# A change to a kernel

A Trainium2 kernel in Tile. Each change is traced through the code before it is run; then its result is given, and at the end why.

## The inputs

From the reference program:

~~~python
kernel_name = 'mk_hybrid_d1_jaxref_r8_64bb93'
~~~

The reference program's inputs, by name, type and shape:

~~~text
L0_attn_a_x: float32 [8, 512, 128]
L0_attn_a_Wq: float32 [128, 128]
L0_attn_a_Wk: float32 [128, 128]
L0_attn_a_Wv: float32 [128, 128]
L0_attn_a_Wb: float32 [16, 128]
L0_attn_a_Wo: float32 [128, 128]
L0_attn_a_conv_q: float32 [128, 4]
L0_attn_a_conv_k: float32 [128, 4]
L0_attn_a_conv_v: float32 [128, 4]
L0_attn_a_o_norm_w: float32 [8]
L0_attn_b_Wq: float32 [128, 128]
L0_attn_b_Wk: float32 [128, 128]
L0_attn_b_Wv: float32 [128, 128]
L0_attn_b_Wo: float32 [128, 128]
L0_attn_b_bo: float32 [128]
L0_ffn_Wg: float32 [128, 8]
L0_ffn_W1: float32 [8, 128, 256]
L0_ffn_W2: float32 [8, 256, 128]
~~~

## The kernel

This version passes the check below. Parts that the changes do not touch are left out, as marked.

~~~python
from contextlib import ExitStack
import concourse.bass as bass
import concourse.tile as tile
from concourse import mybir
from concourse.masks import make_identity
from concourse._compat import with_exitstack
F32 = mybir.dt.float32
BF16 = mybir.dt.bfloat16
I32 = mybir.dt.int32
AF = mybir.ActivationFunctionType
ALU = mybir.AluOpType
AX = mybir.AxisListType
PSUM = bass.MemoryType.PSUM
DRAM = bass.MemoryType.DRAM
P = 128
NH = 16
HD = 8
NB = 8
CH = 64
HB = 4
NE = 8
NF = 256
NBK = 15
V1 = HD + 1
TK = 4
SUB = 4
LANES = 4
LEAD = 4
WTS = 4
GENERAL = 5
SETS = 3
AHEAD = 8
# ... lines 33 to 35 left out
ATT_A_EPS = 1e-6
# ... lines 37 to 39 left out
class Event:
    at = None
class Weaver:
# ... lines 43 to 45 left out
        self.now, self.on, self.lag = 0.0, None, 0.0
        self.live = []
        self.rank = 0
    def took(self, engine, us, lag=0.1, table=None, lands=0.0):
        start = max(self.clock.get(engine, 0.0), self.now if engine == self.on else self.seen())
        if table and table != self.table:
            self.table = table
            start += 1.3
        self.clock[engine] = start + us
        self.now, self.on, self.lag = start + us + lands, engine, lag
    def seen(self):
        return self.now + self.lag
    def goes_on(self, at):
        if at > self.seen():
            self.now, self.on, self.lag = at, None, 0.0
    def spawn(self, stream, rank=None):
        ended = Event()
        def run():
            yield from stream
            ended.at = self.seen()
        state = self.now, self.on, self.lag
        self.live.append([state, self.rank if rank is None else rank, run(), None])
        return ended
# ... lines 69 to 92 left out
class Slots:
    def __init__(self, weaver, pool, shape, key, n, held=None):
        self.weaver, self.pool, self.shape, self.key, self.held = weaver, pool, shape, key, held
        self.free = [(0.0, i) for i in range(n)]
        self.freed = Event()
        self.taken = {}
    def take(self, name):
        while not self.free:
            yield self.freed
        at, i = min(self.free)
        self.free.remove((at, i))
        self.weaver.goes_on(at)
        if self.held:
            t = self.held[i]
        else:
            t = self.pool.tile(self.shape, F32, tag=f"{self.key}{i}", name=f"{self.key}_{name}")
        self.taken[id(t)] = t, i
        return t
    def give(self, t):
        _, i = self.taken.pop(id(t))
        self.free.append((self.weaver.seen(), i))
        self.freed.at = self.weaver.seen()
        self.freed = Event()
class Timed:
    def __init__(self, weaver, engine, key):
        self.weaver, self.engine, self.key = weaver, engine, key
# ... lines 119 to 169 left out
):
    nc = tc.nc
    B, T, D = x.shape
    NCH = T // CH
    ND = NH * HD
    const = ctx.enter_context(tc.tile_pool(name="const", bufs=1))
    dram = ctx.enter_context(tc.tile_pool(name="dram", bufs=2, space=DRAM))
    xp = ctx.enter_context(tc.tile_pool(name="xp", bufs=LEAD + 2))
    work = ctx.enter_context(tc.tile_pool(name="work", bufs=1))
    small = ctx.enter_context(tc.tile_pool(name="small", bufs=1))
    pair = ctx.enter_context(tc.tile_pool(name="pair", bufs=2))
    slots = ctx.enter_context(tc.tile_pool(name="slots", bufs=1))
    ps = ctx.enter_context(tc.tile_pool(name="ps", bufs=1, space=PSUM))
    factors = ps.tile([P, 2, 2, SUB, TK, HD], F32, name="factors")
    weaver = Weaver()
    spawn = weaver.spawn
    pe = Timed(weaver, nc.tensor, "PE")
# ... lines 187 to 189 left out
    sp = Timed(weaver, nc.sync, "SP")
# ... lines 191 to 198 left out
    wg = const.tile([P, NE + 1], F32, name="wg")
    nc.scalar.dma_start(wg[:, 0:NE], f_wg)
    nc.vector.memset(wg[:, NE:], 1.0 / D)
    w12 = dram.tile([NE, P, 2 * NF], F32, name="w12", bufs=1)
    wb = const.tile([P, 3 * D], F32, name="wb")
    wob = const.tile([P, D], F32, name="wob")
    bob = const.tile([P, D], F32, name="bob")
# ... lines 206 to 210 left out
    nc.vector.tensor_scalar(woa, woa, onw, None, ALU.mult)
# ... lines 212 to 217 left out
    hmask = const.tile([P, ND + NH], F32, name="hmask")
    nc.gpsimd.memset(hmask, 1.0)
    for lo, w in ((0, HD), (ND, 1)):
        hm = hmask[:, lo : lo + NH * w].rearrange("p (h e) -> p h e", e=w)
        nc.gpsimd.affine_select(
            out=hm, in_=hm, compare_op=ALU.is_ge, fill=0.0, base=0,
            pattern=[[-HD, NH], [0, w]], channel_multiplier=1,
        )
        nc.gpsimd.affine_select(
            out=hm, in_=hm, compare_op=ALU.is_ge, fill=0.0, base=HD - 1,
            pattern=[[HD, NH], [0, w]], channel_multiplier=-1,
# ... lines 229 to 232 left out
    earlier = const.tile([P, P], BF16, name="earlier")
# ... lines 234 to 236 left out
    helds = [const.tile([P, HB + 1, NE], BF16, name=f"held_{i}") for i in range(SETS)]
    rows_by_expert = [
        [dram.tile([NBK * P, D], F32, name=f"{way}_{i}", bufs=1) for way in ("there", "back")]
        for i in range(SETS)
    ]
    def blocks(rows):
        return rows.rearrange("(i p) d -> p i d", p=P)
    mhalf = const.tile([P, HB], F32, name="mhalf")
    nc.gpsimd.memset(mhalf, -0.5)
    wc = const.tile([P, 3, 4, D], F32, name="wc")
    late = const.tile([P, NB, 3], F32, name="late")
    nc.gpsimd.memset(late, 0.0)
    sbd = const.tile([P, NB, ND + NH], F32, name="sbd")
# ... lines 250 to 267 stand in the diff
        )
        nc.gpsimd.memset(ones, 1.0)
        nc.gpsimd.memset(below, 0.0)
        for e in range(1, NE + 1):
            nc.gpsimd.memset(below[:, e, 0:e], 1.0)
        for i in range(NBK):
# ... lines 274 to 313 stand in the diff
            yield "PE"
            pe.transpose(pt[:, 0:P], wa[:, s * D : (s + 1) * D], ident)
            wT = yield from ys.take(f"wT_{s}")
            wT4 = wT.rearrange("p b t -> p (b t)").rearrange("p (k d) -> p k d", k=4)
            for k in range(4):
                yield "DVE"
                dve.tensor_scalar(wT4[:, k], pt[:, 0:P], cw[:, s, k : k + 1], None, ALU.mult)
            banks.give(pt)
            pt = yield from banks.take(f"wc_{s}")
            yield "PE"
            for k in range(4):
                pe.transpose(pt[:, k * P : (k + 1) * P], wT4[:, k], ident)
            yield "ACT"
            act.copy(wc[:, s].rearrange("p k d -> p (k d)"), pt)
            banks.give(pt)
            ys.give(wT)
    def centred(w, n, name):
        pt = yield from banks.take(f"cw_{name}")
        yield "PE"
        pe.matmul(pt[:, 0:n], centre, w, start=True, stop=True)
        yield "ACT"
        act.copy(w, pt[:, 0:n])
        banks.give(pt)
    xts = {}
    done = {}
    def fired(*key):
        return done.setdefault(key, Event())
    def fire(*key):
        fired(*key).at = weaver.seen()
    def all_of(events):
        for e in events:
            yield e
    def layer_norm(xt, name, tag):
        st = small.tile([P, HB, 6], F32, tag="st" + tag, name=f"st_{name}")
        mv = small.tile([P, HB, 2], F32, tag="mv" + tag, name=f"mv_{name}")
        for j in range(HB):
            yield "DVE"
            dve.bn_stats(st[:, j, :], xt[:, j, :])
            dve.bn_aggr(mv[:, j, :], st[:, j, :])
        rs = small.tile([P, 2, HB], F32, tag="rs" + tag, name=f"rs_{name}")
        yield "POOL"
        pool.tensor_scalar(rs[:, 0], mv[:, :, 1], LN_EPS, None, ALU.add)
# ... lines 356 to 359 left out
        xn = work.tile([P, HB, D], F32, tag="xn" + tag, name=f"xn_{name}")
# ... lines 361 to 367 left out
    def inverse_deviation(xt, mean, name, tag):
# ... lines 369 to 377 left out
        dve.tensor_tensor(rs, rs, ss, ALU.add)
        yield "POOL"
        pool.tensor_scalar(rs, rs, LN_EPS, None, ALU.add)
        pool.tensor_tensor(rs, rs, mhalf, ALU.pow)
        weaver.took("POOL", 0.8)
        return rs
    def transposed(src, dst, name, n=HB):
        pt = yield from banks.take(f"pt_{name}")
        yield "PE"
# ... lines 387 to 389 left out
        act.copy(dst[:, 0 : n * P], pt[:, 0 : n * P])
        banks.give(pt)
    def in_units(dram, c, i):
        return dram[:, c * CH : (c + 1) * CH, :].rearrange("(j i) t d -> i t j d", i=2)[i]
    NS = CH // TK
    ready = {}
    resident = []
    def prepare(c):
        n = f"a{c}"
        scr = dram.tile([3, NB, NH * HD, CH], F32, tag="scr", name=f"scr_{c}")
        scb = dram.tile([NB, NH, CH], F32, tag="scb", name=f"scb_{c}")
        xt = xp.tile([P, HB, D], F32, tag="x", name=f"x_{n}")
        xts[c] = xt
        yield "SP"
        for i in range(2):
            sp.dma_start(xt[i * CH : (i + 1) * CH], in_units(x, c, i))
        xn = yield from layer_norm(xt, n, "a")
        xnT = work.tile([P, NB, CH + 3], F32, tag="xnTa", name=f"xnT_{n}")
        pt = yield from banks.take(f"pt_{n}")
        yield "PE"
        for j in range(HB):
            pe.transpose(pt[:, j * P : (j + 1) * P], xn[:, j, :], ident)
        yield "ACT"
        act.copy(xnT[:, :, 0:3], late)
        act.copy(xnT[:, :, 3:], pt.rearrange("p (b t) -> p b t", b=NB))
        banks.give(pt)
        if c + 1 < NCH:
            yield "ACT"
            act.copy(late, xnT[:, :, CH:])
        qk = pair.tile([P, 2, HD, CH], F32, tag="qk", name=f"qk_{c}", bufs=1)
# ... lines 420 to 426 stand in the diff
            bt = yield from ys.take(f"bt_{n}")
            yield "PE"
            pe.matmul(pb[:NH, :], wa[:, 3 * D :], xnT[:, :, 3:], start=True, stop=True)
            yield "exp"
            act.activation(
                bt[:NH], pb[:NH, :].rearrange("p (b t) -> p b t", b=NB), AF.Tanh, scale=0.5
            )
            banks.give(pb)
            yield "SP"
            sp.dma_start(scb.rearrange("b h t -> h b t"), bt[:NH])
            ys.give(bt)
# ... lines 438 to 443 stand in the diff
                pe.matmul(
                    pp, wc[:, s, k, :], xnT[:, :, k : k + CH], start=(k == 0), stop=(k == 3)
                )
            y = yield from ys.take(f"{n}_{s}")
            yield "silu"
            act.activation(y, pp.rearrange("p (b t) -> p b t", b=NB), AF.Silu)
            banks.give(pp)
            yield "SP"
            sp.dma_start(scr[s].rearrange("b c t -> c b t"), y)
            ys.give(y)
            yield "SP"
            sp.dma_start(
                qk[:, s] if s < 2 else vv, scr[s].rearrange("b (h d) t -> (b h) d t", d=HD)
# ... lines 457 to 475 stand in the diff
        yield "DVE"
# ... lines 477 to 490 stand in the diff
            br.unsqueeze(1).to_broadcast([P, HD, CH]), ALU.mult,
        )
        steps = "p (s i) d -> p s i d"
# ... lines 494 to 502 stand in the diff
        yield "DVE"
        dve.tensor_reduce(kk[:, 0:NP], pr, AX.X, ALU.add)
        yield "DVE"
        dve.tensor_tensor(
            w01, W2[:, :, 0, :], kk[:, 0:NP].unsqueeze(2).to_broadcast([P, NP, 2 * HD]), ALU.mult
# ... lines 508 to 514 stand in the diff
                pr[:, :, i], k4[:, :, 0:2, :],
                W4[:, :, 2 + i, 0:HD].unsqueeze(2).to_broadcast([P, NS, 2, HD]), ALU.mult,
            )
# ... lines 518 to 539 stand in the diff
            yield "DVE"
            dve.tensor_reduce(qks, pq, AX.X, ALU.add)
        products = spawn(of_q())
# ... lines 543 to 550 stand in the diff
            if c >= LEAD + 2:
                yield fired("out", c - LEAD - 2)
# ... lines 553 to 569 stand in the diff
            weaver.now -= 2.6
        weaver.now += 8.0
        yield from all_of([spawn(centred(flat[e][:, 0:NF], NF, f"w1_{e}")) for e in range(NE)])
        resident.extend(flat)
        fire("resident")
    oTs = {}
    def projections(c, g, Wp):
        pj = yield from pjs.take(f"{c}_{g}")
        Wk = factors[:, g % 2, 0]
        def values():
            yield "ACT"
            act.copy(Wk, Wp[:, g * SUB : (g + 1) * SUB, :, 0:HD])
            yield "ACT"
            act.copy(pj[:, :, :, :, HD], Wp[:, g * SUB : (g + 1) * SUB, :, HD:])
        return pj, Wk, spawn(values(), -50)
    def recurring():
        after = yield from sts.take("0_0")
        nc.vector.memset(after[:, 0, TK], 0.0)
        for c in range(NCH):
            yield 10 * c - 5
            yield fired("ready", c)
# ... lines 591 to 597 stand in the diff
            next_pj, next_Wk, next_values = yield from projections(c, 0, Wp)
            for g in range(NS // SUB):
                s0 = g * SUB
                st = after
                last = c + 1 == NCH and g + 1 == NS // SUB
                if not last:
                    after = yield from sts.take(f"{c}_{g + 1}")
                pj = next_pj
                yield next_values
                Wk = next_Wk
                vg = factors[:, g % 2, 1]
                if g + 1 < NS // SUB:
                    next_pj, next_Wk, next_values = yield from projections(c, g + 1, Wp)
                for s in range(SUB):
                    S = st[:, s, TK]
                    yield "DVE"
                    dve.tensor_tensor(
                        pj[:, s, :, :, 0:HD],
                        S.unsqueeze(1).to_broadcast([P, TK, HD, HD]),
                        Wk[:, s].unsqueeze(2).to_broadcast([P, TK, HD, HD]),
                        ALU.mult,
                    )
                    yield "DVE"
                    dve.tensor_reduce(vg[:, s], pj[:, s], AX.X, ALU.add)
                    yield "DVE"
                    dve.tensor_tensor(
                        st[:, s, 0:TK],
                        vg[:, s].unsqueeze(3).to_broadcast([P, TK, HD, HD]),
                        knp[:, s0 + s].unsqueeze(2).to_broadcast([P, TK, HD, HD]),
                        ALU.mult,
                    )
                    terms = st[:, s].rearrange("p i m d -> p m d i")
                    yield "DVE"
                    if s + 1 < SUB or last:
                        dve.tensor_reduce(st[:, s + 1, TK], terms, AX.X, ALU.add)
                    else:
# ... lines 634 to 647 stand in the diff
                            yield "POOL"
                            pool.tensor_tensor(
                                po[:, j], st[:, i : i + SUB, TK],
                                qnp[:, s0 : s0 + SUB, 2 * i + j, :].unsqueeze(2)
                                .to_broadcast([P, SUB, HD, HD]),
                                ALU.mult,
                            )
                        yield "DVE"
                        dve.tensor_reduce(
                            op[:, s0 : s0 + SUB, 2 * i : 2 * i + 2, :]
                            .rearrange("p s j m -> p j s m"),
# ... lines 659 to 674 stand in the diff
            qk[:, 0:2].rearrange("p i s -> p s i").unsqueeze(3).to_broadcast([P, NS, 2, HD]),
            ALU.mult,
        )
# ... lines 678 to 683 stand in the diff
        yield "ACT"
        act.activation(so, o, AF.Square)
        rms = pair.tile([P, CH], F32, tag="rms", name=f"rms_{c}", bufs=1)
        yield "DVE"
        dve.tensor_reduce(rms, so, AX.X, ALU.add)
        dve.scalar_tensor_tensor(rms, nrm[:, 0], ATT_A_EPS * HD * HD, rms, ALU.mult, ALU.add)
        yield "sqrt"
        act.activation(rms, rms, AF.Sqrt, scale=1.0 / HD)
        yield "DVE"
        dve.reciprocal(rms, rms)
        on = pair.tile([P, HD, CH], F32, tag="so", name=f"on_{c}", bufs=1)
# ... lines 695 to 704 stand in the diff
        fire("delta", c)
    def all_experts(xt, xnT, wk, hots, name, tag, m_):
        cb = small.tile([P, HB, NE], F32, tag="base" + tag, name=f"cb_{name}")
        yield "DVE"
        dve.tensor_tensor(
            hots, hots, wk.unsqueeze(3).to_broadcast([P, 2, HB, NE]), ALU.mult
        )
        dve.tensor_tensor(
            cb, hots[:, 0], hots[:, 1], ALU.add
        )
        scaled = {}
        scw = dram.tile([NE, HB * P], F32, tag="scw", name=f"scw_{name}")
        def spread():
            pt = yield from banks.take(f"pw_{name}")
            yield "PE"
            pe.transpose(pt[0 : HB * NE, 0:P], cb.rearrange("p b e -> p (b e)"), ident)
            cT = small.tile([HB * NE, P], F32, tag="cT", name=f"cT_{name}", bufs=2)
            yield "ACT"
            act.copy(cT, pt[0 : HB * NE, 0:P])
            banks.give(pt)
            yield "SP"
            for b in range(HB):
                sp.dma_start(
                    scw[:, b * P : (b + 1) * P], cT[b * NE : (b + 1) * NE]
                )
                last = weaver.now
                weaver.now -= 2.6
            weaver.now = last
        def expert(e):
            if e < 2:
                xs = yield from m_.take(f"xs_{name}_{e}")
                yield "POOL"
                pool.tensor_tensor(xs, xt, cb[:, :, e : e + 1].to_broadcast([P, HB, D]), ALU.mult)
                xsT = yield from wts.take(f"xsT_{name}_{e}")
                yield from transposed(xs, xsT, f"{name}_{e}")
                m_.give(xs)
            else:
                yield spreading
                xsT = yield from wts.take(f"xsT_{name}_{e}")
                yield "SP"
                sp.dma_start(xsT, scw[e : e + 1].to_broadcast([P, HB * P]))
                yield "POOL"
# ... lines 747 to 750 left out
        py = yield from long_banks.take(f"py_{name}")
        summed = None
        for i in range(2 * NE):
# ... lines 754 to 756 left out
            ph = yield from banks.take(f"ph_{name}_{i}")
            hT = yield from hTs.take(f"{name}_{i}")
# ... lines 759 to 776 left out
            summed = spawn(second())
# ... lines 778 to 791 left out
    def moe(xt, name, tag):
# ... lines 793 to 797 left out
        xd, yd = rows_by_expert[own]
        held, m_ = helds[own], ms[own]
# ... lines 800 to 806 left out
        shape = [P, HB, NE]
# ... lines 808 to 894 left out
        up = small.tile([P, NE], F32, tag="up" + tag, name=f"up_{name}")
# ... lines 896 to 912 left out
        rows = small.tile([P, 2 * HB], I32, tag="rows" + tag, name=f"rows_{name}")
        loaded, turns = {}, {}
        def weights():
# ... lines 916 to 925 left out
            for i in range(NBK):
# ... lines 927 to 929 left out
                wt = yield from wts.take(f"{name}_{i}")
                yield "SP"
                now = weaver.now
# ... lines 933 to 940 left out
        for k in range(2):
            for at in range(HB):
                yield fired("weighed", name, k, at)
                yield "POOL"
                sent = pool.indirect_dma_start(
                    out=xd,
                    out_offset=bass.IndirectOffsetOnAxis(ap=rows[:, k * HB + at : k * HB + at + 1], axis=0),
# ... lines 948 to 957 left out
        weaver.now = there
        xsTs_ = {}
        def sorted_rows(g):
# ... lines 961 to 964 left out
            xsT = yield from xsTs.take(f"{name}_{g}")
# ... lines 966 to 970 left out
        for g in range(0, NBK, 4):
            n = min(4, NBK - g)
            yield turned[g]
            xsT = xsTs_[g]
            py = yield from long_banks.take(f"py_{name}_{g}")
            def pair_of(h, m):
                for j in range(m):
                    yield fired("loaded", name, g + h + j)
                ph = yield from banks.take(f"ph_{name}_{g}_{h}")
                yield "PE"
                for j in range(m):
                    for f in range(2):
                        at = (2 * j + f) * P
                        pe.matmul(
                            ph[:, at : at + P], loaded[g + h + j][:, f * P : (f + 1) * P],
                            xsT[:, (h + j) * P : (h + j + 1) * P], start=True, stop=True,
                        )
                hT = yield from hTs.take(f"{name}_{g}_{h}")
                yield "ACT"
                act.activation(hT[:, 0 : 2 * m * P], ph[:, 0 : 2 * m * P], AF.Relu)
                banks.give(ph)
                yield "PE"
                for j in range(m):
                    for f in range(2):
                        at = (2 * j + f) * P
                        pe.matmul(
                            py[:, (h + j) * P : (h + j + 1) * P], hT[:, at : at + P],
                            loaded[g + h + j][:, NF + f * D : NF + (f + 1) * D],
                            start=(f == 0), stop=(f == 1),
                        )
                hTs.give(hT)
                for j in range(m):
                    wts.give(loaded[g + h + j])
                    ahead[own].give(turns[g + h + j])
            pairs = [spawn(pair_of(h, min(2, n - h))) for h in range(0, n, 2)]
            yield from all_of(pairs)
            xsTs.give(xsT)
            if g + 8 < NBK:
                turned[g + 8] = spawn(sorted_rows(g + 8))
            def put(g=g, n=n, py=py):
                yb = yield from ybs.take(f"{name}_{g}")
                yield "ACT"
                act.copy(yb[:, 0:n, :], py[:, 0 : n * P].rearrange("p (b d) -> p b d", b=n))
                long_banks.give(py)
                yield "SP"
                sp.dma_start(blocks(yd)[:, g : g + n, :], yb[:, 0:n, :])
                ybs.give(yb)
# ... lines 1018 to 1033 stand in the diff
        yield "PE"
        for j in range(HB):
            pe.matmul(po[:, j * D : (j + 1) * D], lhsT[:, j], w, start=True, stop=True)
        yield "DVE"
        dve.tensor_tensor(xt, xt, po.rearrange("p (b d) -> p b d", b=HB), ALU.add)
        banks.give(po)
    def attend(c, j, xnT, rs, nrs, att):
        n = f"b{c}_{j}"
        ph = yield from phs.take(n)
        v1 = yield from vs.take(n)
        mn = yield from mns.take(n)
        pp = yield from banks.take(f"pp_{n}")
        yield "PE"
        pe.matmul(pp[:, 0 : 3 * D], xnT[:, j * P : (j + 1) * P], wb, start=True, stop=True)
        yield "ACT"
        act.activation(mn, pp[:, 0 : 2 * D], AF.Relu, scale=nrs[:, j : j + 1])
        act.activation(pp[:, 0 : 2 * D], pp[:, 0 : 2 * D], AF.Relu, scale=rs[:, j : j + 1])
        yield "exp"
        act.activation(mn, mn, AF.Exp, scale=-1.0)
        act.mul(v1[:, 0:ND], pp[:, 2 * D : 3 * D], rs[:, j : j + 1])
        yield "DVE"
        dve.tensor_tensor(ph, pp[:, 0 : 2 * D], mn, ALU.add)
        banks.give(pp)
        mns.give(mn)
        kv = yield from kvs.take(n)
        yield "POOL"
        pool.tensor_tensor(
            kv,
            ph[:, D:].rearrange("p (h d) -> p h d", d=HD).unsqueeze(2)
            .to_broadcast([P, NH, HD, HD]),
            v1[:, 0:ND].rearrange("p (h e) -> p h e", e=HD).unsqueeze(3)
            .to_broadcast([P, NH, HD, HD]),
            ALU.mult,
        )
        kvf = kv.rearrange("p h e d -> p (h e d)")
        qs = yield from qss.take(n)
        q = ph[:, 0:D].rearrange("p (h d) -> p h d", d=HD)
        nh = NH // 2
        def by_q(g):
            pc = yield from banks.take(f"pc_{n}_{g}")
            yield "PE"
# ... lines 1075 to 1092 left out
        both = [spawn(by_q(g)) for g in range(2)]
        multiplied = both + [spawn(by_q_itself())]
        if c > 0:
            qT = yield from qTs.take(n)
            turned = spawn(turn())
        yield from all_of(both)
        kvs.give(kv)
        yield from all_of(multiplied)
        nd = yield from nds.take(n)
        yield "DVE"
        dve.tensor_reduce(nd, qs.rearrange("p (m d) -> p m d", d=HD), AX.X, ALU.add)
        qss.give(qs)
        dn = yield from dns.take(n)
        if c > 0:
            yield turned
            yield fired("state", c - 1, j)
            pS = yield from banks.take(f"pS_{n}")
            yield "PE"
            for i in range(2):
                pe.matmul(
                    pS[i * CH : (i + 1) * CH, 0 : ND + NH], qT[:, i * CH : (i + 1) * CH],
                    sbd[:, 2 * j + i, :], start=True, stop=True,
                )
            qTs.give(qT)
            yield "DVE"
            dve.scalar_tensor_tensor(
                dn, nd[:, ND:], ATT_B_EPS, pS[:, ND : ND + NH], ALU.add, ALU.add
            )
            dve.tensor_tensor(nd[:, 0:ND], nd[:, 0:ND], pS[:, 0:ND], ALU.add)
            banks.give(pS)
        else:
            yield "DVE"
            dve.scalar_tensor_tensor(dn, nd[:, ND:], ATT_B_EPS, nd[:, ND:], ALU.add, ALU.max)
        yield "DVE"
        dve.reciprocal(dn, dn)
        dve.tensor_tensor(
            att[:, j, :].rearrange("p (h d) -> p h d", d=HD),
            nd[:, 0:ND].rearrange("p (h d) -> p h d", d=HD),
            dn.unsqueeze(2).to_broadcast([P, NH, HD]), ALU.mult,
        )
        nds.give(nd)
# ... lines 1134 to 1159 stand in the diff
        spawn(keep())
    def linear_attention(c, xt, tag):
        n = f"b{c}"
        xnT_ = yield from xns.take(f"xnT_{n}")
        xnT = xnT_.rearrange("p b d -> p (b d)")
        yield from transposed(xt, xnT, n)
        pm = yield from banks.take(f"pm_{n}")
        yield "PE"
        for j in range(HB):
            pe.matmul(
                pm[:, j : j + 1], xnT[:, j * P : (j + 1) * P], wg[:, NE:], start=True, stop=True
            )
        mean = small.tile([P, HB], F32, tag="mean" + tag, name=f"mean_{n}")
        yield "DVE"
        dve.tensor_copy(mean, pm[:, 0:HB])
        banks.give(pm)
        rs = yield from inverse_deviation(xt, mean, n, tag)
        nrs = small.tile([P, HB], F32, tag="nrs" + tag, name=f"nrs_{n}")
        yield "DVE"
        dve.tensor_scalar(nrs, rs, -1.0, None, ALU.mult)
        def biased():
            yield "POOL"
            pool.tensor_tensor(xt, xt, bob.unsqueeze(1).to_broadcast([P, HB, D]), ALU.add)
        bias = spawn(biased())
        att = yield from xns.take(f"att_{n}")
        yield from all_of([spawn(attend(c, j, xnT, rs, nrs, att)) for j in range(HB)])
        yield from transposed(att, xnT, f"t_{n}")
        xns.give(att)
        yield bias
        yield from add_projected(xt, xnT_, wob, n)
        xns.give(xnT_)
    def layers(lane):
        for c in range(lane, NCH, LANES):
            tag = "ABCD"[lane]
            yield 10 * c
            yield fired("delta", c)
            xt = xts[c]
            yield from add_projected(xt, oTs[c], woa, f"a{c}")
            fire("added", c)
            yield from moe(xt, f"f{c}", tag)
            yield from linear_attention(c, xt, tag)
# ... lines 1201 to 1212 left out
def kernel(**inputs):
# ... lines 1214 to 1235 left out
    for name, v in laid.items():
        v = _np.ascontiguousarray(v)
        arrays[f"in_{name}_dram"] = v
        args.append(nc.dram_tensor(f"in_{name}_dram", v.shape, _mybir.dt.from_np(v.dtype), kind="ExternalInput").ap())
    for i, (shape, dtype) in enumerate(_OUTS):
        dt = _mybir.dt.from_np(_np.dtype(dtype))
        args.append(nc.dram_tensor(f"out_{i}_dram", shape, dt, kind="ExternalOutput").ap())
# ... lines 1243 to 1246 left out
~~~

## The check

Each version is built for the chip and then run in the instruction-level simulator with its race detector on. The run must end, and the outputs must be finite and agree with the reference within bounds. A version can fail by a data race, a semaphore race, a deadlock, NaN or inf, wrong values, a read of memory that it has not written, or a refusal by the build. The simulator fills memory that was never written with NaN and refuses most reads of bytes that still belong to an earlier tile. Tile gives a tile its slot at its first write; tiles of one tag take their slots in the order in which the code first writes them, while other ready work may be reordered; a deadlock over slots is found when the kernel is built. The race detector takes semaphore waits and drains, with what follows from them, as order. Queue order serves between TensorE's matmuls and transposes, except in the row-tile case below; on another engine it does not order a compute instruction's write after an earlier compute instruction's read, whatever the distance. It also counts as data races, when nothing orders them, two engines on one PSUM bank and 32-partition quadrant, reads included; two matmuls from different row tiles of one tiling mode into one bank and quadrant; and two Pool instructions in which different Q7 cores both read or both write the same 16 partitions, the cores being counted from each operand's start partition. A wait on an engine's compute instruction covers its earlier compute instructions. Most reads of SBUF or PSUM bytes last written under another tensor's name are refused, padding included.

## Change 1, to the kernel above

~~~diff
--- before.py
+++ after.py
@@ -250,18 +250,41 @@
     v1s = [const.tile([P, ND + NH], F32, name=f"v1_{i}") for i in range(3)]
     for i in range(3):
         nc.gpsimd.memset(v1s[i][:, ND:], 1.0)
-    def load_later_weights():
-        for half in range(2):
-            es = slice(half * NE // 2, (half + 1) * NE // 2)
-            nc.scalar.dma_start(w12[es, :, 0:NF], f_w1[es])
-            for f in range(2):
-                nc.scalar.dma_start(
-                    w12[es, :, NF + f * D : NF + (f + 1) * D], f_w2[es, f * P : (f + 1) * P, :]
-                )
-        nc.scalar.dma_start(wb, b_wT)
-        nc.scalar.dma_start(wob, b_woT)
-        nc.scalar.dma_start(bob, b_bo.to_broadcast([P, D]))
-        nc.gpsimd.memset(earlier, 1.0)
+    def held_in(n, shape, key, pool_=slots):
+        return Slots(weaver, pool_, shape, key, n)
+    banks = held_in(GENERAL, [P, 512], "s", ps)
+    long_banks = held_in(7 - GENERAL, [P, 512], "y", ps)
+    ys = held_in(4, [P, NB, CH], "y")
+    sts = held_in(2, [P, SUB + 1, TK + 1, HD, HD], "st")
+    pjs = held_in(2, [P, SUB, TK, HD, V1], "pj")
+    pos = held_in(2, [P, 2, SUB, HD, HD], "po")
+    mns = held_in(2, [P, 2 * D], "mn")
+    phs = held_in(3, [P, 2 * D], "ph")
+    vs = Slots(weaver, None, None, "v", 3, v1s)
+    kvs = held_in(2, [P, NH, HD, HD], "kv")
+    qss = held_in(1, [P, (NH + 2) * HD * HD], "qs")
+    qTs = held_in(2, [P, P], "qT")
+    nds = held_in(2, [P, ND + NH], "nd")
+    dns = held_in(2, [P, NH], "dn")
+    ups = held_in(1, [P, 2, ND + NH], "up")
+    xsTs = held_in(3, [P, HB * P], "xsT")
+    hTs = held_in(3, [P, HB * P], "hT")
+    ybs = held_in(2, [P, HB, D], "yb")
+    xns = held_in(LANES + 1, [P, HB, D], "xn")
+    ms = [held_in(3, [P, HB, D], f"m{i}") for i in range(SETS)]
+    wts = held_in(SETS * WTS, [P, 2 * NF], "wt")
+    ahead = [Slots(weaver, None, None, "ahead", AHEAD, list(range(AHEAD))) for _ in range(SETS)]
+    sets = Slots(weaver, None, None, "set", SETS, list(range(SETS)))
+    def loading_later_weights():
+        for w, by in ((wb, b_wT), (wob, b_woT), (bob, b_bo.to_broadcast([P, D]))):
+            yield "SP"
+            sp.dma_start(w, by)
+        fire("wb")
+        zero = yield from ms[0].take("zero")
+        yield "POOL"
+        pool.memset(zero, 0.0)
+        yield "POOL"
+        pool.memset(earlier, 1.0)
         nc.gpsimd.affine_select(
             out=earlier, in_=earlier, compare_op=ALU.is_gt, fill=0.0, base=0, pattern=[[1, P]],
             channel_multiplier=-1,
@@ -274,40 +297,23 @@
             nc.gpsimd.memset(first[:, i, :], float(P * i))
         for held in helds:
             nc.gpsimd.memset(held[:, HB, :], 0.0)
-        zero = slots.tile([P, 4 * D], F32, tag="m00", name="zero")
-        nc.gpsimd.memset(zero, 0.0)
+        for half in range(2):
+            es = slice(half * NE // 2, (half + 1) * NE // 2)
+            for to, by in [(slice(0, NF), f_w1[es])] + [
+                (slice(NF + f * D, NF + (f + 1) * D), f_w2[es, f * P : (f + 1) * P, :])
+                for f in range(2)
+            ]:
+                yield "SP"
+                sp.dma_start(w12[es, :, to], by)
+                weaver.took("SP", 1.5)
         for xd, _ in rows_by_expert:
             for g in range(0, NBK, 4):
                 n = min(4, NBK - g)
-                nc.scalar.dma_start(
-                    blocks(xd)[:, g : g + n, :],
-                    zero[:, 0 : n * D].rearrange("p (i d) -> p i d", i=n),
-                )
-    def held_in(n, shape, key, pool_=slots):
-        return Slots(weaver, pool_, shape, key, n)
-    banks = held_in(GENERAL, [P, 512], "s", ps)
-    long_banks = held_in(7 - GENERAL, [P, 512], "y", ps)
-    ys = held_in(2, [P, NB, CH], "y")
-    sts = held_in(2, [P, SUB + 1, TK + 1, HD, HD], "st")
-    pjs = held_in(2, [P, SUB, TK, HD, V1], "pj")
-    pos = held_in(2, [P, 2, SUB, HD, HD], "po")
-    mns = held_in(2, [P, 2 * D], "mn")
-    phs = held_in(3, [P, 2 * D], "ph")
-    vs = Slots(weaver, None, None, "v", 3, v1s)
-    kvs = held_in(2, [P, NH, HD, HD], "kv")
-    qss = held_in(1, [P, (NH + 2) * HD * HD], "qs")
-    qTs = held_in(2, [P, P], "qT")
-    nds = held_in(2, [P, ND + NH], "nd")
-    dns = held_in(2, [P, NH], "dn")
-    ups = held_in(2, [P, ND + NH], "up")
-    xsTs = held_in(3, [P, HB * P], "xsT")
-    hTs = held_in(3, [P, HB * P], "hT")
-    ybs = held_in(2, [P, HB, D], "yb")
-    xns = held_in(LANES + 1, [P, HB, D], "xn")
-    ms = [held_in(3, [P, HB, D], f"m{i}") for i in range(SETS)]
-    wts = held_in(SETS * WTS, [P, 2 * NF], "wt")
-    ahead = [Slots(weaver, None, None, "ahead", AHEAD, list(range(AHEAD))) for _ in range(SETS)]
-    sets = Slots(weaver, None, None, "set", SETS, list(range(SETS)))
+                yield "SP"
+                sp.dma_start(blocks(xd)[:, g : g + n, :], zero[:, 0:n, :])
+                weaver.now -= 2.6
+        weaver.now += 2.6
+        ms[0].give(zero)
     def weights_of_taps():
         for s in range(3):
             pt = yield from banks.take(f"wa_{s}")
@@ -420,7 +426,7 @@
         vv = pair.tile([P, HD, CH], F32, tag="vv", name=f"vv_{c}", bufs=1)
         be = pair.tile([P, CH], F32, tag="be", name=f"be_{c}", bufs=1)
         kq = pair.tile([P, 2, CH, HD], F32, tag="kq", name=f"kq_{c}")
-        sq = pair.tile([P, 2, CH, HD], F32, tag="t8", name=f"sq_{c}", bufs=1)
+        sq = [pair.tile([P, CH, HD], F32, tag=f"t8{s}", name=f"sq_{c}_{s}", bufs=1) for s in range(2)]
         nrm = pair.tile([P, 2, CH], F32, tag="nrm", name=f"nrm_{c}")
         def beta():
             pb = yield from banks.take(f"pb_{n}")
@@ -438,6 +444,7 @@
             yield "SP"
             sp.dma_start(be, scb.rearrange("b h t -> (b h) t"))
         def convolved(s):
+            yield tapped[0]
             pp = yield from banks.take(f"pp_{n}_{s}")
             for k in range(4):
                 yield "PE"
@@ -457,19 +464,21 @@
             )
             if s < 2:
                 yield "ACT"
-                act.activation(sq[:, s].rearrange("p t d -> p d t"), qk[:, s], AF.Square)
+                act.activation(sq[s].rearrange("p t d -> p d t"), qk[:, s], AF.Square)
                 weaver.took("ACT", 0.55)
                 yield "ACT"
                 act.copy(kq[:, s].rearrange("p t d -> p d t"), qk[:, s])
                 weaver.took("ACT", 0.55)
-        landed = [spawn(beta())] + [spawn(convolved(s)) for s in (1, 0, 2)]
+        landed = [spawn(convolved(1)), spawn(convolved(2)), spawn(beta()), spawn(convolved(0))]
         qn, kn = kq[:, 0], kq[:, 1]
-        for e in landed[1:3]:
-            yield e
-        yield "DVE"
-        dve.tensor_reduce(nrm, sq, AX.X, ALU.add)
-        yield "DVE"
-        dve.tensor_scalar(nrm, nrm, ATT_A_EPS * ATT_A_EPS, None, ALU.max)
+        def norms(s):
+            yield landed[0 if s else 3]
+            yield "DVE"
+            dve.tensor_reduce(nrm[:, s], sq[s], AX.X, ALU.add)
+            yield "DVE"
+            dve.tensor_scalar(nrm[:, s], nrm[:, s], ATT_A_EPS * ATT_A_EPS, None, ALU.max)
+        of_queries = spawn(norms(0))
+        yield from norms(1)
         rk = pair.tile([P, CH], F32, tag="rk", name=f"rk_{c}", bufs=1)
         yield "sqrt"
         act.activation(rk, nrm[:, 1], AF.Sqrt, scale=4.0)
@@ -477,14 +486,14 @@
         dve.reciprocal(rk, rk)
         br = pair.tile([P, CH], F32, tag="br", name=f"br_{c}", bufs=1)
         nbr = pair.tile([P, CH], F32, tag="nbr", name=f"nbr_{c}", bufs=1)
-        yield landed[0]
+        yield landed[2]
         yield "DVE"
         dve.scalar_tensor_tensor(br, be, 1.0, rk, ALU.add, ALU.mult)
         dve.scalar_tensor_tensor(nbr, br, -2.0, rk, ALU.mult, ALU.mult)
         yield "DVE"
         W = pair.tile([P, CH, 2 * HD], F32, tag="W", name=f"W_{c}")
         dve.tensor_tensor(W[:, :, 0:HD], kn, nbr.unsqueeze(2).to_broadcast([P, CH, HD]), ALU.mult)
-        yield landed[3]
+        yield landed[1]
         yield "DVE"
         dve.tensor_tensor(
             W[:, :, HD:].rearrange("p t m -> p m t"), vv,
@@ -494,9 +503,9 @@
         W4, k4, q4 = (t.rearrange(steps, i=TK) for t in (W, kn, qn))
         W2, k2 = (t.rearrange(steps, i=2) for t in (W, kn))
         NP = CH // 2
-        spare = pair.tile([P, 2 * CH, HD], F32, tag="t8", name=f"spare_{c}", bufs=1)
-        w01 = spare[:, 0:CH].rearrange("p t d -> p (t d)").rearrange("p (s d) -> p s d", s=NP)
-        pr = spare[:, CH : CH + NP]
+        spare = pair.tile([P, CH, HD], F32, tag="t81", name=f"spare_{c}", bufs=1)
+        w01 = spare.rearrange("p t d -> p (t d)").rearrange("p (s d) -> p s d", s=NP)
+        pr = spare[:, 0:NP]
         kk = pair.tile([P, CH], F32, tag="kk", name=f"kk_{c}", bufs=1)
         yield "DVE"
         dve.tensor_tensor(pr, W2[:, :, 1, 0:HD], k2[:, :, 0, :], ALU.mult)
@@ -508,7 +517,7 @@
         )
         yield "DVE"
         dve.tensor_tensor(W2[:, :, 1, :], W2[:, :, 1, :], w01, ALU.add)
-        pr = spare[:, 0:CH].rearrange("p (s i j) d -> p s i j d", i=2, j=2)
+        pr = spare.rearrange("p (s i j) d -> p s i j d", i=2, j=2)
         for i in range(2):
             yield "DVE"
             dve.tensor_tensor(
@@ -518,22 +527,20 @@
         kk2 = kk.rearrange("p (s i j) -> p s i j", i=2, j=2)
         yield "DVE"
         dve.tensor_reduce(kk2, pr, AX.X, ALU.add)
-        taken = [
-            spare[:, i * CH : (i + 1) * CH].rearrange("p (s i w) d -> p s i (w d)", i=2, w=2)
-            for i in range(2)
-        ]
+        taken = spare.rearrange("p (s i w) d -> p s i (w d)", i=2, w=2)
         for j in range(2):
-            yield "POOL"
-            pool.tensor_tensor(
-                taken[j], W4[:, :, j, :].unsqueeze(2).to_broadcast([P, NS, 2, 2 * HD]),
+            yield "DVE"
+            dve.tensor_tensor(
+                taken, W4[:, :, j, :].unsqueeze(2).to_broadcast([P, NS, 2, 2 * HD]),
                 kk2[:, :, :, j].unsqueeze(3).to_broadcast([P, NS, 2, 2 * HD]), ALU.mult,
             )
-        for j in range(2):
-            yield "DVE"
-            dve.tensor_tensor(W4[:, :, 2:4, :], W4[:, :, 2:4, :], taken[j], ALU.add)
+            yield "DVE"
+            dve.tensor_tensor(W4[:, :, 2:4, :], W4[:, :, 2:4, :], taken, ALU.add)
         qks = pair.tile([P, TK, NS], F32, tag="qk0", name=f"qk0_{c}")
         def of_q():
-            pq = spare[:, 0:CH].rearrange("p (i s) d -> p i s d", i=TK)
+            yield of_queries
+            pq = pair.tile([P, CH, HD], F32, tag="t80", name=f"pq_{c}", bufs=1)
+            pq = pq.rearrange("p (i s) d -> p i s d", i=TK)
             for to, i, j in ((0, 0, 0), (1, 1, 1), (2, 1, 0), (3, 2, 3)):
                 yield "POOL"
                 pool.tensor_tensor(pq[:, to], q4[:, :, i, :], k4[:, :, j, :], ALU.mult)
@@ -543,8 +550,9 @@
         ready[c] = W4, k4, q4, nrm, qks
         fire("ready", c)
         yield products
+    tapped = []
     def preparing():
-        yield spawn(weights_of_taps())
+        tapped.append(spawn(weights_of_taps()))
         for c in range(NCH):
             if c >= 2:
                 yield fired("recurred", c - 2)
@@ -553,17 +561,21 @@
             yield 10 * c - 15
             yield from prepare(c)
             if c == 0:
-                load_later_weights()
-                spawn(centred(wg[:, 0:NE], NE, "wg"))
-                spawn(centred(wb, 3 * D, "wb"))
+                spawn(loading_later_weights(), 5)
+                def centring():
+                    yield from centred(wg[:, 0:NE], NE, "wg")
+                    yield fired("wb")
+                    yield from centred(wb, 3 * D, "wb")
+                spawn(centring(), 5)
         flat = [wc[:, s].rearrange("p k d -> p (k d)") for s in range(3)]
         for i in range(2):
             t = yield from ys.take(f"w{i}")
             flat.append(t.rearrange("p b t -> p (b t)"))
         t = pair.tile([P, 2, HD, CH], F32, tag="qk", name="wqk", bufs=1)
         flat += [t[:, i].rearrange("p d t -> p (d t)") for i in range(2)]
-        t = pair.tile([P, 2 * CH, HD], F32, tag="t8", name="w8", bufs=1)
-        flat += [t[:, i * CH : (i + 1) * CH].rearrange("p t d -> p (t d)") for i in range(2)]
+        for i in range(2):
+            t = pair.tile([P, CH, HD], F32, tag=f"t8{i}", name=f"w8{i}", bufs=1)
+            flat.append(t.rearrange("p t d -> p (t d)"))
         for e in range(NE):
             yield "SP"
             sp.dma_start(flat[e][:, 0 : 2 * NF], w12[e])
@@ -591,7 +603,7 @@
             if c >= 3:
                 yield fired("added", c - 3)
             Wp, knp, qnp, nrm, qk = ready.pop(c)
-            vn = pair.tile([P, NS, TK, HD], F32, tag="vn", name=f"vn_{c}", bufs=1)
+            vns = []
             o = pair.tile([P, CH, HD], F32, tag="o", name=f"o_{c}")
             op = o.rearrange("p (s i) m -> p s i m", i=TK)
             summed = []
@@ -634,14 +646,21 @@
                         dve.tensor_reduce(after[:, 0, TK], terms, AX.X, ALU.add)
                 pjs.give(pj)
                 def outputs(
-                    st=st, c=c, g=g, s0=s0, op=op, qnp=qnp, vn=vn, vg=vg,
+                    st=st, c=c, g=g, s0=s0, op=op, qnp=qnp, vns=vns, vg=vg,
                     copied=None if last else after
                 ):
+                    def keep():
+                        weaver.goes_on(weaver.now + 2.0)
+                        if c > 0:
+                            yield fired("vn", c - 1)
+                        if not vns:
+                            vns.append(pair.tile([P, NS, TK, HD], F32, tag="vn", name=f"vn_{c}", bufs=1))
+                        yield "ACT"
+                        act.copy(vns[0][:, s0 : s0 + SUB], vg)
+                    kept = spawn(keep())
                     if copied is not None:
-                        yield "ACT"
-                        act.copy(st[:, SUB, TK], copied[:, 0, TK])
-                    yield "ACT"
-                    act.copy(vn[:, s0 : s0 + SUB], vg)
+                        yield "POOL"
+                        pool.tensor_copy(st[:, SUB, TK], copied[:, 0, TK])
                     def output(i):
                         po = yield from pos.take(f"{c}_{g}_{i}")
                         for j in range(2):
@@ -659,16 +678,19 @@
                             po, AX.X, ALU.add,
                         )
                         pos.give(po)
-                    yield from all_of([spawn(output(i)) for i in range(2)])
+                    yield from all_of([spawn(output(i)) for i in range(2)] + [kept])
                     sts.give(st)
                 summed.append(spawn(outputs(), -50))
             fire("recurred", c)
             fire("tail", c)
-            spawn(ending(c, vn, o, op, nrm, qk, summed), -99)
-    def ending(c, vn, o, op, nrm, qk, summed):
-        oc = pair.tile([P, NS, TK, HD], F32, tag="oc", name=f"oc_{c}", bufs=1)
+            spawn(ending(c, vns, o, op, nrm, qk, summed), -99)
+    def ending(c, vns, o, op, nrm, qk, summed):
         by = [qk[:, i].unsqueeze(2).to_broadcast([P, NS, HD]) for i in range(TK)]
         yield from all_of(summed)
+        if c > 0:
+            yield fired("delta", c - 1)
+        vn = vns[0]
+        oc = pair.tile([P, NS, TK, HD], F32, tag="so", name=f"oc_{c}", bufs=1)
         yield "DVE"
         dve.tensor_tensor(
             oc[:, :, 0:2, :], vn[:, :, 0:2, :],
@@ -678,6 +700,7 @@
         yield "DVE"
         dve.scalar_tensor_tensor(oc[:, :, 2, :], vn[:, :, 3, :], -1.0, by[3], ALU.mult, ALU.mult)
         dve.tensor_tensor(oc[:, :, 3, :], vn[:, :, 0, :], by[2], ALU.mult)
+        fire("vn", c)
         dve.tensor_tensor(oc[:, :, 1, :], oc[:, :, 1, :], oc[:, :, 3, :], ALU.add)
         dve.tensor_tensor(op[:, :, 0:3, :], op[:, :, 0:3, :], oc[:, :, 0:3, :], ALU.add)
         so = pair.tile([P, CH, HD], F32, tag="so", name=f"so_{c}", bufs=1)
@@ -695,10 +718,12 @@
         dve.tensor_tensor(
             on.rearrange("p m t -> p t m"), o, rms.unsqueeze(2).to_broadcast([P, CH, HD]), ALU.mult
         )
+        if c >= 2:
+            yield fired("added", c - 2)
         sco = dram.tile([NB, NH * HD, CH], F32, tag="sco", name=f"sco_{c}")
         yield "SP"
         sp.dma_start(sco.rearrange("b (h m) t -> (b h) m t", m=HD), on)
-        oT = work.tile([P, NB, CH], F32, tag="oT", name=f"oT_{c}", bufs=3)
+        oT = work.tile([P, NB, CH], F32, tag="oT", name=f"oT_{c}", bufs=2)
         yield "SP"
         sp.dma_start(oT, sco.rearrange("b c t -> c b t"))
         oTs[c] = oT.rearrange("p (j i) t -> p j (i t)", i=2)
@@ -1018,16 +1043,22 @@
             stored.append(spawn(put()))
         yield from all_of(stored)
         for k in range(2):
+            g = yield from m_.take(f"g_{name}_{k}")
             for at in range(HB):
                 yield "POOL"
                 pool.indirect_dma_start(
-                    out=xt[:, at, :], out_offset=None, in_=yd,
+                    out=g[:, at, :], out_offset=None, in_=yd,
                     in_offset=bass.IndirectOffsetOnAxis(ap=rows[:, k * HB + at : k * HB + at + 1], axis=0),
-                    compute_op=ALU.add,
                 )
                 back = weaver.now
                 weaver.now -= 3.0
-        weaver.now = back
+            def add(g=g, back=back):
+                weaver.goes_on(back)
+                yield "DVE"
+                dve.tensor_tensor(xt, xt, g, ALU.add)
+                m_.give(g)
+            added = spawn(add())
+        yield added
         sets.give(own)
     def add_projected(xt, lhsT, w, name):
         po = yield from banks.take(f"po_{name}")
@@ -1134,26 +1165,26 @@
         dns.give(dn)
         def keep():
             if c + 1 < NCH:
+                pu = yield from banks.take(f"pu_{n}")
+                pu2 = pu[:, 0 : 2 * (ND + NH)].rearrange("p (i e) -> p i e", i=2)
+                yield "PE"
                 for i in range(2):
                     rows = slice(i * CH, (i + 1) * CH)
-                    pu = yield from banks.take(f"pu_{n}_{i}")
-                    yield "PE"
-                    pe.matmul(
-                        pu[:, 0 : ND + NH], ph[rows, D:], v1[rows], start=True, stop=True
-                    )
-                    sb = sbd[:, 2 * j + i, :]
-                    if c == 0:
-                        yield "DVE"
-                        dve.tensor_tensor(sb, pu[:, 0 : ND + NH], hmask, ALU.mult)
-                        banks.give(pu)
-                    else:
-                        up = yield from ups.take(f"{n}_{i}")
-                        yield "DVE"
-                        dve.tensor_tensor(up, pu[:, 0 : ND + NH], hmask, ALU.mult)
-                        banks.give(pu)
-                        yield "POOL"
-                        pool.tensor_tensor(sb, sb, up, ALU.add)
-                        ups.give(up)
+                    pe.matmul(pu2[:, i], ph[rows, D:], v1[rows], start=True, stop=True)
+                sb = sbd[:, 2 * j : 2 * j + 2, :]
+                own_head = hmask.unsqueeze(1).to_broadcast([P, 2, ND + NH])
+                if c == 0:
+                    yield "DVE"
+                    dve.tensor_tensor(sb, pu2, own_head, ALU.mult)
+                    banks.give(pu)
+                else:
+                    up = yield from ups.take(n)
+                    yield "DVE"
+                    dve.tensor_tensor(up, pu2, own_head, ALU.mult)
+                    banks.give(pu)
+                    yield "DVE"
+                    dve.tensor_tensor(sb, sb, up, ALU.add)
+                    ups.give(up)
                 fire("state", c, j)
             phs.give(ph)
             vs.give(v1)
~~~

### Trace

1. The hunks in order.
 - Slot set-up moves up; `ys` 2→4, `ups` 2×[P,144]→1×[P,2,144]. `load_later_weights` becomes the stream `loading_later_weights`, on SP and Pool, with `zero` from `ms[0]`.
 - `sq` becomes two tiles, tags `t80` and `t81`; `spare` halves onto `t81`, `pq` goes onto `t80`.
 - `convolved` waits on `tapped[0]`; `landed` is reordered; `norms(s)` is split.
 - `taken` is one view of `spare`, used by DVE only.
 - `w8` becomes two tiles.
 - `vn` is allocated late inside `keep`, gated by event `vn`; the state copy moves to Pool.
 - `oc` joins tag `so`, gated by `delta`; `oT` bufs 3→2, gated by `added`.
 - In `moe` the gather lands in `g` and a DVE add follows.
 - `attend.keep` puts both state matmuls in one bank `pu`.

2. Space. `ys` adds 2 × 8·64·4 = 4096 B. The `oc` tag goes (16·4·8·4 = 2048 B) and one `oT` buffer goes (2048 B). `t8` of 4096 B becomes 2048 + 2048. `ups` stays 2·144·4 = 1152 B. The net is 0, apart from padding. PSUM keeps 5 + 2 banks and `factors`.

3. `landed = [convolved(1), convolved(2), beta, convolved(0)]`. `norms(1)` waits on `landed[0]`, the keys, and reads `sq[1]`; `norms(0)` waits on `landed[3]`, which writes `sq[0]`. `br` reads `be` after `landed[2]`, beta. `vv` is read after `landed[1]`. Every index names the stream that writes the bytes.

4. Does `spare` overwrite live bytes? `w01` covers all 64 rows of `spare`, and `pr` is rows 0:32. `pr` is written, reduced into `kk[:, 0:NP]`, and only then is `w01` written, all on DVE in code order. The later `pr` and `taken` follow the same way: multiply, add, multiply, add. Tile supplies the waits by access. `spare` is first written after `norms(1)` read `sq[1]`, both on tag `t81`. `pq` is first written after `yield of_queries`, so after the read of `sq[0]` on `t80`. The next chunk starts after `yield products`. Both tags keep their order.

5. Can `keep` in `outputs` read a `vg` that group g+2 has already overwritten? `vg = factors[:, g % 2, 1]`, and `keep` may be held by `yield fired("vn", c - 1)`. `sts` has two slots. In group 0, st_0 and st_1 are held; group 1 executes `sts.take` for st_2, which needs `sts.give(st_0)`, reached only after `all_of([...] + [kept])`. So the copy of group 0 is written before group 2 writes `factors[:, 0, 1]`. A middle group behaves alike. The last group takes no slot, but nothing follows it. The slot wait covers this reuse.

6. Do the new events form a cycle? `keep` of c waits `vn` c-1, fired in `ending(c-1)`, which waits `summed` of c-1 and `delta` c-2. `ending(c-1)` then waits `added` c-3 before `sco` and `oT`, and `added` c-3 needs `delta` c-3 and its lane's preceding chunk c-7. Everything points to earlier chunks, and chunk 0 has no such wait. `oT` with two buffers is first written for c after `added` c-2, whose matmuls read `oTs[c-2]`. No cycle is visible. `oc`, `so` and `on` share one buffer, and each is first written after the earlier one's last read has been emitted within `ending`, while the next chunk waits on `delta`.

7. `tapped[0]` exists before the first `prepare`. `weights_of_taps` takes one `ys` slot and one bank at a time and gives them back, and `convolved` takes its own only after that wait. At the end `flat` keeps two of four `ys` slots for good, where two remain. `centring` waits on `wb` before using it. The weaver's scheduling lines for rank 5 are left out, so the exact emission time of `earlier` and `below` cannot be shown.

8. `moe`: `g` is a [P, HB, D] slot of `m_`. Four plain gathers write all four `at` rows, so `add` reads only written bytes; then `xt + g` on DVE. `added` holds only k=1, but k=0's add writes the same `xt`, so Tile orders the two when they are emitted. The outcome turns on nothing visible here.

9. `attend.keep`. The new lines are `pu = yield from banks.take(...)`, `pu2 = pu[:, 0 : 2 * (ND + NH)]` and, for i = 0, 1, `pe.matmul(pu2[:, i], ph[rows, D:], v1[rows], start=True, stop=True)`. ND + NH = 144. Output i = 0 takes columns 0..143, bytes 0..575; i = 1 takes columns 144..287, bytes 576..1151. One `banks` tile is [P, 512] fp32, 2048 B, exactly one bank, so both outputs are in it. Shape and bound are legal.

10. Which row tiles? `rows` is 0:64 for i = 0 and 64:128 for i = 1, so K = 64 with operands starting at partitions 0 and 64. The Trainium skill's TensorE page states that the row of the tile position comes from where `lhsT` and `rhs` start in SBUF. The stationary operand is `ph[rows, D:]`, 64 × 128, so M = 128: the output covers all four quadrants from partition 0. These are the row tiles at 0 and 64 of one tiling mode, writing the same bank and all four of its quadrants.

11. Does anything order the two? They are consecutive on PE; only `yield "PE"` stands before the loop, and nothing between them is read by another engine. The removed code took a separate bank for each i (`pu_{n}_{i}`), so its two row tiles had different banks. Disjoint columns do not help: the Trainium skill's PSUM page says different row tiles may not access one bank at the same time and that two such TensorE writes into one bank × quadrant raise the collision. Between these two TensorE instructions only queue order applies, and it does not serve across row tiles of one tiling mode in one bank and quadrant. No semaphore wait is added for the pair.

12. Is the pair reached? `keep` runs it if `c + 1 < NCH`, so already at c = 0, j = 0 given more than one chunk; the code's handling of `c > 0` and four lanes presumes that. `start=True` on the second clears the first's bits but not its data, and neither accumulates, so values alone would survive.

13. Weighing: the slot, event and indexing changes close. The unseen weaver lines leave only a possible emission-order question. The two row tiles in one bank are unordered on every schedule, on every non-final chunk, so a PSUM bank conflict counted as a data race is expected first.

Verdict before the run: it fails with a data race (chance of passing: 4 in 100).

### Result

The version failed with a data race.

~~~text
PsumBankConflict: PSUM bank conflict (core 0): PE WRITE(s_pu_b0_0_1781) and the earlier PE WRITE(s_pu_b0_0_1781) both use PSUM bank 2, partitions 0-31, and nothing orders them: the earlier instruction is PE instruction #222 and engine PE is only synchronized with PE instructions through #217. PSUM collision: two Tensor Engine matmuls from different row tiles (stationary operands at SBUF partitions 0 and 64, tiling mode 64x128) write the same PSUM bank quadrant (partitions 0-127 and 0-127) without ordering. The PE array runs different row tiles of one tiling mode concurrently; on trn2 this is NRT error 1004 (PSUM_COLLISION) at 4 or more fp32 columns per matmul and silently wrong sums at 1-2 columns.
Prior Instruction I-1785 :  PE Matmult wait:S[DVE_49]>=406 out=[dt.float32@s_pu_b0_0_1781_set:[[512, 128], [1, 144]]] in=[dt.float32@v1_0_141_set:[[144, 64], [1, 144]], dt.float32@ph_b0_0_1633_set+128:[[256, 64], [1, 128]]] start_tensor_calc=True stop_tensor_calc=True tile_size=(64, 128) tile_position=(0, 0) 
Current Instruction I-1786 :  PE Matmult out=[dt.float32@s_pu_b0_0_1781_set+144:[[512, 128], [1, 144]]] in=[dt.float32@v1_0_141_set+9216:[[144, 64], [1, 144]], dt.float32@ph_b0_0_1633_set+16512:[[256, 64], [1, 128]]] start_tensor_calc=True stop_tensor_calc=True tile_size=(64, 128) tile_position=(64, 0)  update:S[PE_49]+=2
~~~

## Trying a fix

Steps 9 to 11 found it: I-1785 at tile_position (0, 0) and I-1786 at (64, 0) both write s_pu_b0_0_1781, bank 2, while PE is synchronized only through #217. Each row tile needs its own bank tile; the wide `up` and its single DVE add can stay.

~~~diff
--- before.py
+++ after.py
@@ -1166,21 +1166,19 @@
         def keep():
             if c + 1 < NCH:
-                pu = yield from banks.take(f"pu_{n}")
-                pu2 = pu[:, 0 : 2 * (ND + NH)].rearrange("p (i e) -> p i e", i=2)
-                yield "PE"
+                sb = sbd[:, 2 * j : 2 * j + 2, :]
+                up = sb
+                if c > 0:
+                    up = yield from ups.take(n)
                 for i in range(2):
                     rows = slice(i * CH, (i + 1) * CH)
-                    pe.matmul(pu2[:, i], ph[rows, D:], v1[rows], start=True, stop=True)
-                sb = sbd[:, 2 * j : 2 * j + 2, :]
-                own_head = hmask.unsqueeze(1).to_broadcast([P, 2, ND + NH])
-                if c == 0:
+                    pu = yield from banks.take(f"pu_{n}_{i}")
+                    yield "PE"
+                    pe.matmul(
+                        pu[:, 0 : ND + NH], ph[rows, D:], v1[rows], start=True, stop=True
+                    )
                     yield "DVE"
-                    dve.tensor_tensor(sb, pu2, own_head, ALU.mult)
+                    dve.tensor_tensor(up[:, i], pu[:, 0 : ND + NH], hmask, ALU.mult)
                     banks.give(pu)
-                else:
-                    up = yield from ups.take(n)
-                    yield "DVE"
-                    dve.tensor_tensor(up, pu2, own_head, ALU.mult)
-                    banks.give(pu)
+                if c > 0:
                     yield "DVE"
                     dve.tensor_tensor(sb, sb, up, ALU.add)
~~~

Each matmul now writes its own `banks` tile. Two live tiles never share a bank, and a reused bank is written only after the DVE read of its earlier tile. `up` keeps its one slot; its holder waits only for a bank, and no printed bank holder waits for `ups`, so no cycle arises. SBUF and PSUM totals stay. A later fault that the stopped run hid, in the `vn` or gather changes, is the remaining risk; a pass is likely. Chance of passing: 83 in 100.

The patched version passed the check.

The run confirms the cause in the simulator; the patched version was not run on a chip. The patch cures the fault, giving up the shared bank and the one wide multiply but keeping the single DVE add. "Each row tile needs its own bank tile" is too strong: a wait between the two writes to one bank would also order them. No other printed place shows this slip; no run tested the other hunks alone.

## Why change 1 failed

The rule is in the message and on the Trainium skill's PSUM page: different row tiles may not write one bank and quadrant at the same time, and disjoint columns do not help. Before the change, each half took its own bank tile, and a DVE multiply read it before `banks.give(pu)`. A chip would be harmed too: at 144 columns the message gives error 1004.

The trace in hindsight. Steps 9 to 11 decided it. The recounts agree: 144 columns, 576 and 1152 bytes of 2048, and a net SBUF change of 0.

Step 11 is false in "so its two row tiles had different banks". The removed loop called `banks.give(pu)` before the next take, so the second could get the same one of 5 slots. The protection there was also the DVE read between.

Step 7 left the emission order of `earlier` and `below` open, resting on left-out weaver lines. Step 8 left the add for k = 0 open, outside the awaited `added`. Step 13 goes too far in saying that the event changes close. The old code waited for both `convolved(1)` and `convolved(0)` before `fire("ready", c)`. The new main path of `prepare` no longer waits for `convolved(0)`, which writes the queries in `kq[:, 0]`, before `fire("ready", c)`, and no printed wait stands between that write and the read of `qnp` in `outputs`. Their emission order rests on the left-out weaver lines. The patched version keeps all three pieces of code and passes in the simulator, which settles them for the check only.

To carry over. When a change merges two PSUM tiles into one bank, check the start partitions of the matmul operands: K = 64 halves at 0 and 64 are different row tiles, and neither disjoint columns nor queue order protects their shared bank and quadrants.
